# A change to a kernel

A Trainium2 kernel in raw Bass. Each change is traced through the code before it is run; then its result is given, and at the end why.

## The inputs

The reference program's inputs, by name, type and shape:

~~~text
x: float32 [4, 256, 256]
fside_BxSxS_0: float32 [4, 256, 256]
cond_512: float32 [4, 64]
L0_cond_w: float32 [256]
L0_cond_u: float32 [256]
L0_ffn_router: float32 [256, 8]
L0_ffn_w_up_gate: float32 [8, 256, 352]
L0_ffn_w_down: float32 [8, 176, 256]
L0_ffn_shared_w_up_gate: float32 [256, 1408]
L0_ffn_shared_w_down: float32 [704, 256]
L1_cond_w: float32 [256]
L1_cond_u: float32 [256]
L1_ffn_W_up: float32 [256, 256]
L1_ffn_W_down: float32 [256, 256]
L1_ffn_W_gate: float32 [8, 256]
L1_ffn_W_expert: float32 [256, 256]
~~~

## The kernel

This version passes the check below. Parts that the changes do not touch are left out, as marked.

~~~python
from contextlib import ExitStack
import concourse.bass as bass
from concourse import mybir
F32 = mybir.dt.float32
BF16 = mybir.dt.bfloat16
U32 = mybir.dt.uint32
ALU = mybir.AluOpType
ACT = mybir.ActivationFunctionType
AX = mybir.AxisListType
P = 128
B, T, C = 4, 256, 256
CH = C // P
NT = B * T // P
TB = T // P
E, CAP = 8, 320
I, J = 176, 704
IA = 112
IB = I - IA
JC = J // P
JR = J - JC * P
SLOTS = E * CAP
EXP30 = 10686474581524.463
ROUNDS = ((0, 2), (2, 3), (3, 4))
NCHUNK = JC + 1
SPLIT = 4
TURN_AT = {1: 6, 2: 11, 3: 16}
ROUTE_AT = (7, 11, 16)
RANK_AT = (8, 12, 17)
STEPS0_PER_CHUNK = 1
LN1_AT = 11
def adaln_ffn(nc, x_cm, x_tm, k_cm, cond, wu, router, sup, sdn, mup, mdn, l1w, l1e, out):
    slots_in = nc.dram_tensor("slots_in", (SLOTS, C), F32).ap()
    slots_out = nc.dram_tensor("slots_out", (SLOTS, C), F32).ap()
    with ExitStack() as ctx:
        def sb(name, shape, dt=F32):
            return ctx.enter_context(nc.sbuf_tensor(name, shape, dt))
        def sem(name):
            return ctx.enter_context(nc.semaphore(name))
        def sems(name, n):
            return [sem(f"{name}{i}") for i in range(n)]
        k = sb("k", [P, B, CH, T])
        xc = sb("xc", [P, B, CH, T])
        xt = sb("xt", [P, NT, C])
        ek = sb("ek", [P, B, CH, T])
        ekv = sb("ekv", [P, B, CH, T])
        euk = sb("euk", [P, 2, B, CH, T])
# ... lines 47 to 70 left out
        before = sb("before", [P, P], BF16)
        ones = sb("ones", [P, P], BF16)
        iota_e = sb("iota_e", [P, E])
        zero = sb("zero", [P, 512])
        gate_a = sb("gate_a", [P, 2, CAP])
        hid = sb("hid", [P, 2, NCHUNK, T])
        buf = sb("buf", [P, 2, 5, C])
        bufT = sb("bufT", [P, 2, CH, 2 * CAP])
        hidm = sb("hidm", [IA, 2, 2, CAP])
        outb = sb("outb", [P, 2, 3, C])
        got = ek[:].rearrange("p b c t -> p (b c t)").rearrange("p (k n d) -> p k n d", k=2, n=TB * 2)
        got2 = ekv[:].rearrange("p b c t -> p (b c t)").rearrange("p (k n d) -> p k n d", k=2, n=TB * 2)
        lg = sb("lg", [P, NT, E])
        lgm = sb("lgm", [P, NT, E])
        eq = sb("eq", [P, NT, E])
        cand = sb("cand", [P, 2, NT, E])
        oh = sb("oh", [P, 2, NT, E])
        hot = sb("hot", [P, NT, E], BF16)
        ohp = sb("ohp", [P, 2, NT, E])
        top = sb("top", [P, 2, NT])
        first = sb("first", [P, 2, NT])
        eidx = sb("eidx", [P, 2, NT])
        pos = sb("pos", [P, 2, NT])
        posc = sb("posc", [P, 2, NT])
        over = sb("over", [P, 2, NT])
        slot = sb("slot", [P, 2, NT])
        valid = sb("valid", [P, 2, NT])
        put_at = sb("put_at", [P, 2, NT], U32)
        get_at = sb("get_at", [P, 2, NT], U32)
        dtop = sb("dtop", [P, NT])
        dth = sb("dth", [P, NT])
        cw = sb("cw", [P, 2, NT])
        h1 = sb("h1", [P, 2, CH, T])
        hid1 = sb("hid1", [P, 2, CH, T])
# ... lines 105 to 108 left out
        def bank(name):
            return ctx.enter_context(nc.psum_tensor(name, [P, 512], F32))
# ... lines 111 to 121 left out
        for kind, _, j in chunks:
# ... lines 123 to 127 left out
        for l, b in exp_order:
            n_exp += CH + (l == 0) + ((l, b) == (0, 0))
            exp_count[l, b] = n_exp
        EXP0 = [exp_count[0, b] for b in range(B)]
        EXP1 = [exp_count[1, b] for b in range(B)]
        def chunk_before(c):
            need = 0
            for b_ in chunk_banks[c]:
                last = max((i for i in range(c) if b_ in chunk_banks[i]), default=-1)
                need = max(need, last + 1)
            return need
        ld_k, ld_x = sems("ld_k", B), sems("ld_x", B)
        ld_small, ld_cond, ld_router = sem("ld_small"), sem("ld_cond"), sem("ld_router")
        ld_sup, ld_sdn, ld_xt = sems("ld_sup", 3), sem("ld_sdn"), sem("ld_xt")
        ld_mup, ld_mdn = sems("ld_mup", 4), sem("ld_mdn")
        ld_l1 = sem("ld_l1")
        consts = sem("consts")
        zeroed = sem("zeroed")
        prep = sem("prep")
        exp_done = sem("exp_done")
        tanh_done = sem("tanh_done")
        vec = sem("vec")
        h0_ready = sem("h0_ready")
        htp_ready = sem("htp_ready")
        htok_ready = sem("htok_ready")
        lg_ready = sem("lg_ready")
        den_ready = sem("den_ready")
        ln_done = sem("ln_done")
        rec_ready = sem("rec_ready")
        hot_ready = sem("hot_ready")
        pos_ready = sem("pos_ready")
        dtop_ready = sem("dtop_ready")
        dth_ready = sem("dth_ready")
        put_ready = sem("put_ready")
        routed = sem("routed")
        up_ready = sem("up_ready")
# ... lines 164 to 189 left out
        def got_of(b, j, i):
            g = got if b < 2 else got2
            return g[:, j, (b % 2) * TB + i]
        def store_expert(sp, e):
            sp.wait_ge(mo_taken, 2 * (e + 1))
            rows = slots_out[e * CAP:(e + 1) * CAP]
            sp.dma_start(rows[0:2 * P].rearrange("(r p) d -> p r d", p=P), outb[:, e % 2, 0:2]).then_inc(written[e % 2], 16)
            sp.dma_start(rows[2 * P:CAP], outb[0:CAP - 2 * P, e % 2, 2]).then_inc(written[e % 2], 16)
        def ranks(pe, mm, r):
            b0, b1 = ROUNDS[r]
            n0, n1 = b0 * TB, b1 * TB
            pe.wait_ge(hot_ready, r + 1)
            dst = tp[1][:, 64 + n0 * E:64 + n1 * E]
            last = mm(dst, before[:], hot[:, n0:n1], True, n1 == 1)
            for n in range(n1 - 1):
                lo = max(n + 1, n0)
                last = mm(tp[1][:, 64 + lo * E:64 + n1 * E], ones[:], hot[:, n:n + 1].to_broadcast([P, n1 - lo, E]), False, n == n1 - 2)
            last.then_inc(pos_ready, 1)
        @block.sync
        def _(sp):
            sp.dma_start(wu_s[:], wu).then_inc(ld_small, 16)
            sp.dma_start(k[:, 0], k_cm[:, 0]).then_inc(ld_k[0], 16)
            sp.dma_start(cond_s[:], cond.unsqueeze(0).to_broadcast([P, B, 64])).then_inc(ld_cond, 16)
            sp.dma_start(xc[:, 0], x_cm[:, 0]).then_inc(ld_x[0], 16)
            sp.dma_start(turn[:, 0, P:], router[:, 0]).then_inc(ld_router, 16)
# ... lines 215 to 235 left out
            sp.dma_start(l1e_s[:], l1e).then_inc(ld_l1, 16)
            sp.wait_ge(scattered, 16 * 2 * NT)
            for q in range(E // 2):
                if q >= 2:
# ... lines 240 to 246 left out
            for n in range(NT):
                sp.wait_ge(y_done, n + 1)
                sp.dma_start(out[n * P:(n + 1) * P], xt[:, n]).then_inc(stored, 16)
            sp.wait_ge(stored, 16 * NT)
        @block.gpsimd
        def _(pool):
            nc.gpsimd.memset(zero[:], 0.0).then_inc(consts, 1)
            nc.gpsimd.memset(ident[:], 0.0).then_inc(consts, 1)
            nc.gpsimd.memset(ones[:], 1.0).then_inc(consts, 1)
            for e in range(E):
                nc.gpsimd.memset(iota_e[:, e:e + 1], float(e)).then_inc(consts, 1)
            pool.wait_ge(consts, 3 + E)
            nc.gpsimd.affine_select(out=ident[:], in_=ident[:], compare_op=ALU.not_equal, fill=1.0, base=0,
                                    pattern=[[-1, P]], channel_multiplier=1).then_inc(consts, 1)
            for c in range(CH):
                eye = turn[:, c, c * E:c * E + P]
                nc.gpsimd.affine_select(out=eye, in_=zero[:, 0:P], compare_op=ALU.not_equal, fill=1.0, base=0,
                                        pattern=[[-1, P]], channel_multiplier=1).then_inc(consts, 1)
            nc.gpsimd.affine_select(out=before[:], in_=ones[:], compare_op=ALU.is_ge, fill=0.0, base=-1,
                                    pattern=[[1, P]], channel_multiplier=-1).then_inc(consts, 1)
            def cap(a):
                nc.gpsimd.tensor_scalar(a, a, EXP30, 0.0, ALU.min, ALU.max).then_inc(prep, 1)
            for b in range(B):
                pool.wait_ge(exp_done, EXP0[b])
                cap(ek[:, b])
                cap(euk[:, 0, b])
                pool.wait_ge(prep, 4 * b + 1)
                nc.gpsimd.tensor_tensor(ekv[:, b], ek[:, b], k[:, b], ALU.mult).then_inc(prep, 1)
                pool.wait_ge(prep, 4 * b + 2)
                if b >= 2:
                    pool.wait_ge(h0_ready, b - 1)
                nc.gpsimd.tensor_tensor(euv[:, b % 2], euk[:, 0, b], k[:, b], ALU.mult).then_inc(prep, 1)
            for b in range(B):
                pool.wait_ge(exp_done, EXP1[b])
                cap(euk[:, 1, b])
                pool.wait_ge(prep, 4 * B + 2 * b + 1)
                nc.gpsimd.tensor_tensor(k[:, b], euk[:, 1, b], k[:, b], ALU.mult).then_inc(prep, 1)
            pool.wait_ge(zeroed, 160)
            for r, (b0, b1) in enumerate(ROUNDS):
                pool.wait_ge(put_ready, r + 1)
                pool.wait_ge(htok_ready, b1 * TB)
                for n in range(b0 * TB, b1 * TB):
                    for j in range(2):
                        nc.gpsimd.indirect_dma_start(
                            out=slots_in, out_offset=bass.IndirectOffsetOnAxis(ap=put_at[:, j, n:n + 1], axis=0),
                            in_=htok[:, n], in_offset=None, bounds_check=SLOTS - 1, oob_is_err=False).then_inc(scattered, 16)
            pool.wait_ge(written[0], 32 * (E // 2))
            pool.wait_ge(written[1], 32 * (E // 2))
            pool.wait_ge(q1_ready, B)
            pool.wait_ge(routed, len(ROUNDS))
            for b in range(B):
                for i in range(TB):
                    for j in range(2):
                        nc.gpsimd.indirect_dma_start(
                            out=got_of(b, j, i), out_offset=None, in_=slots_out,
                            in_offset=bass.IndirectOffsetOnAxis(ap=get_at[:, j, b * TB + i:b * TB + i + 1], axis=0)).then_inc(gathered[b], 16)
        @block.scalar
        def _(act):
            act.wait_ge(ld_small, 16)
            nc.scalar.activation(ew[:, 0], wu_s[:, 0:2], ACT.Exp).then_inc(exp_done, 1)
            act.wait_ge(exp_done, 1)
            nc.scalar.activation(ew[:, 1], ew[:, 0], ACT.Exp, scale=-1.0).then_inc(exp_done, 1)
            def exps(l, b):
                if l == 0:
                    act.wait_ge(ld_k[b], 16)
                    nc.scalar.activation(ek[:, b], k[:, b], ACT.Exp).then_inc(exp_done, 1)
                for c in range(CH):
                    nc.scalar.activation(euk[:, l, b, c], k[:, b, c], ACT.Exp, bias=wu_s[:, 2 + l, c:c + 1]).then_inc(exp_done, 1)
                if (l, b) == (0, 0):
                    act.wait_ge(vec, 1)
                    nc.scalar.activation(gate_t[:, 0], zsum[:], ACT.Exp, scale=-1.0).then_inc(exp_done, 1)
            def guess0():
                act.wait_ge(den_ready, 1)
                nc.scalar.activation(rden[:], df[:], ACT.Ln).then_inc(ln_done, 1)
                act.wait_ge(ln_done, 1)
                nc.scalar.activation(rden[:], rden[:], ACT.Exp, scale=-1.0).then_inc(rec_ready, 1)
            def guess1():
                act.wait_ge(den_ready, 2 * B)
                nc.scalar.activation(euk[:, 1], ek[:], ACT.Ln).then_inc(ln_done, 1)
                act.wait_ge(ln_done, 2)
                nc.scalar.activation(euk[:, 1], euk[:, 1], ACT.Exp, scale=-1.0).then_inc(rec_ready, 1)
            def tanh_x(b):
                act.wait_ge(ld_x[b], 16)
                nc.scalar.activation(xc[:, b], xc[:, b], ACT.Tanh, scale=0.5).then_inc(tanh_done, 1)
# ... lines 331 to 337 left out
            def turned(b):
                act.wait_ge(htp_ready, b + 1)
                for i in range(TB):
                    rows = tp[i][:, 0:2 * (P + E)].rearrange("p (c d) -> p c d", d=P + E)[:, :, 0:P]
                    nc.scalar.copy(htok[:, b * TB + i].rearrange("p (c d) -> p c d", d=P), rows).then_inc(htok_ready, 1)
                for i in range(TB):
                    nc.scalar.copy(lg[:, b * TB + i], tp[i][:, P:P + E]).then_inc(lg_ready, 1)
            def silu(c):
                act.wait_ge(up_ready, c + 1)
# ... lines 347 to 357 left out
                else:
                    src, dst = bank0[P - IB:P, 0:CAP], gate_a[0:IB, c % 2]
                nc.scalar.activation(dst, src, ACT.Silu).then_inc(silu_ready, 1)
            def take_bufT(q):
                for i in range(3):
                    act.wait_ge(btp_ready, 3 * q + i + 1)
                    n = min(2, 5 - 2 * i)
                    dst = bufT[:, q % 2, :, 2 * i * P:(2 * i + n) * P]
                    src = tp[(3 * q + i) % 2][:, 0:n * CH * P].rearrange("p (c s) -> p c s", c=CH)
                    nc.scalar.copy(dst, src).then_inc(bufT_ready, 1)
            def take_out(e):
                if e >= 2:
                    act.wait_ge(written[e % 2], 32 * (e // 2))
                act.wait_ge(mo_ready, 2 * e + 1)
                nc.scalar.copy(outb[:, e % 2, 0:2], dn[0][:].rearrange("p (r d) -> p r d", r=2)).then_inc(mo_taken, 1)
                act.wait_ge(mo_ready, 2 * e + 2)
                nc.scalar.copy(outb[0:CAP - 2 * P, e % 2, 2], dn[1][0:CAP - 2 * P, 0:C]).then_inc(mo_taken, 1)
            turned(0)
            for c in range(nearly):
# ... lines 377 to 380 left out
                for r, (b0, b1) in enumerate(ROUNDS):
                    if c == ROUTE_AT[r]:
                        act.wait_ge(dtop_ready, r + 1)
                        nc.scalar.activation(dth[:, b0 * TB:b1 * TB], dtop[:, b0 * TB:b1 * TB], ACT.Tanh, scale=0.5).then_inc(dth_ready, 1)
            take_bufT(0)
            for e in range(E):
# ... lines 387 to 397 left out
            def tanh_x1(b):
                act.wait_ge(x1T_ready, b + 1)
                if b >= 2:
                    act.wait_ge(ex_ready, b - 1)
                nc.scalar.activation(h1[:, b % 2], tp[b % 2][:].rearrange("p (c t) -> p c t", c=CH), ACT.Tanh, scale=0.5).then_inc(tanh1_done, 1)
# ... lines 403 to 413 left out
        def _(v):
            ticks = [0]
            def tick(ins):
                ticks[0] += 1
                ins.then_inc(vec, 1)
                return ticks[0]
            def after(n):
                v.wait_ge(vec, n)
            v.wait_ge(ld_cond, 16)
            tick(nc.vector.reduce_sum(zsum[:], cond_s[:], AX.X))
            tick(nc.vector.memset(nb[:, :, T:T + 1], 0.0))
            tick(nc.vector.memset(db[:, :, T:T + 1], 0.0))
            v.wait_ge(exp_done, exp_count[0, 0])
            after(tick(nc.vector.tensor_scalar(gate_t[:, 1], gate_t[:, 0], 1.0, None, ALU.add)))
            after(tick(nc.vector.reciprocal(gate_t[:, 2], gate_t[:, 1])))
# ... lines 429 to 431 left out
            for l in range(2):
                for b in range(B):
                    n = tick(nc.vector.tensor_scalar(decay[:, l, b], ew[:, 1, l], halfp[:, b:b + 1], None, ALU.mult))
            after(n)
            def scans(src, fwd, bwd, dec, b):
                for c in range(CH):
                    d = dec[c].to_broadcast([P, T])
                    tick(nc.vector.tensor_tensor_scan(fwd[:, c], d, src[:, b, c], 0.0, ALU.mult, ALU.add))
                    n = tick(nc.vector.tensor_tensor_scan(rev(bwd[:, c, 0:T]), d, rev(src[:, b, c]), 0.0, ALU.mult, ALU.add))
                after(n)
            def both_ways(fwd, bwd, dec):
                for c in range(CH):
                    n = tick(nc.vector.scalar_tensor_tensor(out=fwd[:, c], in0=bwd[:, c, 1:T + 1], scalar=dec[c],
                                                            in1=fwd[:, c], op0=ALU.mult, op1=ALU.add))
                after(n)
            def newton(den, r0):
                after(tick(nc.vector.tensor_tensor(den, den, r0, ALU.mult)))
                after(tick(nc.vector.scalar_tensor_tensor(out=den, in0=den, scalar=-2.0, in1=r0, op0=ALU.add, op1=ALU.mult)))
            def wkv(l, b, step):
                eu = euk[:, l, b]
                dec = [decay[:, l, b, c:c + 1] for c in range(CH)]
                den, num = (df[:], nf[:]) if l == 0 else (ek[:, b], ekv[:, b])
                pooled = 4 * b if l == 0 else 4 * B + 2 * b
                if step == 0:
                    if l == 0:
                        v.wait_ge(prep, pooled + 1)
                    scans(ek, df, db, dec, b)
                elif step == 1:
                    both_ways(df, db, dec)
                    v.wait_ge(prep, pooled + (2 if l == 0 else 1))
                    after(tick(nc.vector.tensor_tensor(df[:], eu, df[:], ALU.add)))
                    nc.vector.tensor_scalar(den, df[:], 1e-8, None, ALU.max).then_inc(den_ready, 1)
                elif step == 2:
                    if l == 0:
                        v.wait_ge(prep, pooled + 3)
                    scans(ekv, nf, nb, dec, b)
                    both_ways(nf, nb, dec)
                elif step == 3:
                    v.wait_ge(prep, pooled + (4 if l == 0 else 2))
                    after(tick(nc.vector.tensor_tensor(num, nf[:], euv[:, b % 2] if l == 0 else k[:, b], ALU.add)))
                    if l == 0 and b == 0:
                        v.wait_ge(rec_ready, 1)
                        newton(den, rden[:])
                    elif l == 0:
                        v.wait_ge(den_ready, b + 1)
                        after(tick(nc.vector.reciprocal(den, den)))
                elif l == 0:
                    scale = noscale if b == 0 else oscale
                    after(tick(nc.vector.scalar_tensor_tensor(out=nf[:], in0=nf[:], scalar=scale[:, b:b + 1],
                                                              in1=df[:], op0=ALU.mult, op1=ALU.mult)))
                    v.wait_ge(tanh_done, b + 1)
                    nc.vector.scalar_tensor_tensor(out=xc[:, b], in0=xc[:, b], scalar=1.0, in1=nf[:],
                                                   op0=ALU.add, op1=ALU.mult).then_inc(h0_ready, 1)
                    v.wait_ge(h0_ready, b + 1)
                else:
                    if b == 0:
                        v.wait_ge(rec_ready, 2)
                    newton(den, eu)
                    nc.vector.scalar_tensor_tensor(out=eu, in0=num, scalar=noscale[:, b:b + 1],
                                                   in1=den, op0=ALU.mult, op1=ALU.mult).then_inc(q1_ready, 1)
                    v.wait_ge(q1_ready, b + 1)
            def hidden(c):
                v.wait_ge(silu_ready, c + 1)
                banks = [hb[i] for i in chunk_banks[c]]
                kind, b, j = chunks[c]
                if kind == "shared":
                    if b >= 2:
                        v.wait_ge(sh_ready, b - 1)
                    if j < JC:
                        up, g, dst = banks[0][:, T:2 * T], gate_a[:, c % 2, 0:T], hid[:, b % 2, j]
                    else:
                        up, g, dst = banks[0][0:JR, 0:T], gate_a[0:JR, c % 2, 0:T], hid[0:JR, b % 2, j]
                else:
                    e = b
                    if e >= 2:
                        v.wait_ge(mo_ready, 2 * (e - 1))
                    if j == 0:
                        up, g, dst = banks[1][0:IA, 0:CAP], gate_a[0:IA, c % 2], hidm[:, e % 2, 0]
                    else:
                        up, g, dst = banks[0][0:IB, 0:CAP], gate_a[0:IB, c % 2], hidm[0:IB, e % 2, 1]
                nc.vector.tensor_tensor(dst, up, g, ALU.mult).then_inc(hid_ready, 1)
            def take_shared(b):
                v.wait_ge(sh_ready, b + 1)
                if b == 0:
                    v.wait_ge(ld_xt, 16)
                t = xt[:, b * TB:(b + 1) * TB]
                nc.vector.tensor_tensor(t, dn[b % 2][:].rearrange("p (n d) -> p n d", n=TB), t, ALU.add).then_inc(sh_taken, 1)
            def route(r):
                b0, b1 = ROUNDS[r]
                s = slice(b0 * TB, b1 * TB)
                n = (b1 - b0) * TB
                iota = iota_e[:].unsqueeze(1).to_broadcast([P, n, E])
                wide = lambda a: a.unsqueeze(2).to_broadcast([P, n, E])
                if r == 0:
                    v.wait_ge(consts, 7 + E)
                v.wait_ge(lg_ready, b1 * TB)
                for j, src in enumerate((lg, lgm)):
                    after(tick(nc.vector.tensor_reduce(top[:, j, s], src[:, s], AX.X, ALU.max)))
                    after(tick(nc.vector.tensor_tensor(eq[:, s], src[:, s], wide(top[:, j, s]), ALU.is_equal)))
                    after(tick(nc.vector.scalar_tensor_tensor(out=cand[:, j, s], in0=eq[:, s], scalar=-float(E), in1=iota,
                                                              op0=ALU.mult, op1=ALU.add)))
                    after(tick(nc.vector.tensor_reduce(first[:, j, s], cand[:, j, s], AX.X, ALU.min)))
                    after(tick(nc.vector.tensor_tensor(oh[:, j, s], cand[:, j, s], wide(first[:, j, s]), ALU.is_equal)))
                    if j == 0:
                        after(tick(nc.vector.scalar_tensor_tensor(out=lgm[:, s], in0=oh[:, 0, s], scalar=-3e38, in1=lg[:, s],
                                                                  op0=ALU.mult, op1=ALU.add)))
                nc.vector.tensor_tensor(hot[:, s], oh[:, 0, s], oh[:, 1, s], ALU.add).then_inc(hot_ready, 1)
                nc.vector.tensor_tensor(dtop[:, s], top[:, 0, s], top[:, 1, s], ALU.subtract).then_inc(dtop_ready, 1)
                tick(nc.vector.tensor_scalar(eidx[:, :, s], first[:, :, s], float(E), None, ALU.add))
            def place(r):
                b0, b1 = ROUNDS[r]
                s = slice(b0 * TB, b1 * TB)
                v.wait_ge(pos_ready, r + 1)
                counts = tp[0][:, s.start * E:s.stop * E].rearrange("p (n e) -> p n e", e=E)
                tick(nc.vector.tensor_tensor(ohp[:, 0, s], counts, oh[:, 0, s], ALU.mult))
                after(tick(nc.vector.tensor_tensor(ohp[:, 1, s], counts, oh[:, 1, s], ALU.mult)))
                after(tick(nc.vector.tensor_reduce(pos[:, :, s], ohp[:, :, s], AX.X, ALU.add)))
                tick(nc.vector.scalar_tensor_tensor(out=slot[:, :, s], in0=eidx[:, :, s], scalar=float(CAP), in1=pos[:, :, s],
                                                    op0=ALU.mult, op1=ALU.add))
                after(tick(nc.vector.tensor_scalar(over[:, :, s], pos[:, :, s], float(CAP), float(2 * SLOTS), ALU.is_ge, ALU.mult)))
                nc.vector.tensor_tensor(put_at[:, :, s], slot[:, :, s], over[:, :, s], ALU.add).then_inc(put_ready, 1)
                tick(nc.vector.tensor_scalar(posc[:, :, s], pos[:, :, s], float(CAP - 1), None, ALU.min))
                after(tick(nc.vector.tensor_scalar(valid[:, :, s], pos[:, :, s], float(CAP), None, ALU.is_lt)))
                tick(nc.vector.scalar_tensor_tensor(out=get_at[:, :, s], in0=eidx[:, :, s], scalar=float(CAP), in1=posc[:, :, s],
                                                    op0=ALU.mult, op1=ALU.add))
                v.wait_ge(dth_ready, r + 1)
                tick(nc.vector.tensor_scalar(cw[:, 0, s], dth[:, s], 0.5, 0.5, ALU.mult, ALU.add))
                after(tick(nc.vector.tensor_scalar(cw[:, 1, s], dth[:, s], -0.5, 0.5, ALU.mult, ALU.add)))
                nc.vector.tensor_tensor(cw[:, :, s], cw[:, :, s], valid[:, :, s], ALU.mult).then_inc(routed, 1)
            for step in range(5):
                wkv(0, 0, step)
            steps0 = [(0, b, i) for b in range(1, B) for i in range(5)]
            steps1 = [(1, b, i) for b in range(B) for i in range(4)]
            last1 = [(1, b, 4) for b in range(B)]
            for c in range(nearly):
                hidden(c)
                for r in range(len(ROUNDS)):
                    if c == ROUTE_AT[r]:
                        route(r)
                    if c == RANK_AT[r]:
                        place(r)
                if steps0:
                    wkv(*steps0.pop(0))
                elif c > RANK_AT[-1]:
                    wkv(*steps1.pop(0))
                if c < (B - 1) * NCHUNK and c % NCHUNK == NCHUNK - 1:
                    take_shared(c // NCHUNK)
            for c in range(nearly, nlate):
                hidden(c)
                if steps1:
                    wkv(*steps1.pop(0))
                    if steps1 and c % 2 == 0:
                        wkv(*steps1.pop(0))
                elif c - nearly > LN1_AT and last1:
                    wkv(*last1.pop(0))
            for c in range(nlate, nchunks):
                hidden(c)
            def combine(b):
                v.wait_ge(gathered[b], 16 * 2 * TB)
                if b == 0:
                    v.wait_ge(routed, len(ROUNDS))
                v.wait_ge(sh_taken, b + 1)
                for i in range(TB):
                    n_ = b * TB + i
                    n = tick(nc.vector.scalar_tensor_tensor(out=xt[:, n_], in0=got_of(b, 0, i), scalar=cw[:, 0, n_:n_ + 1],
                                                            in1=xt[:, n_], op0=ALU.mult, op1=ALU.add))
                after(n)
                for i in range(TB):
                    n_ = b * TB + i
                    nc.vector.scalar_tensor_tensor(out=xt[:, n_], in0=got_of(b, 1, i), scalar=cw[:, 1, n_:n_ + 1],
                                                   in1=xt[:, n_], op0=ALU.mult, op1=ALU.add).then_inc(x1_ready, 1)
            def gate_x1(b):
                v.wait_ge(tanh1_done, b + 1)
                nc.vector.scalar_tensor_tensor(out=h1[:, b % 2], in0=h1[:, b % 2], scalar=1.0, in1=euk[:, 1, b],
                                               op0=ALU.add, op1=ALU.mult).then_inc(h1_ready, 1)
            combine(0)
            gate_x1(0)
            take_shared(B - 1)
            combine(1)
            for b in range(B):
# ... lines 612 to 616 left out
                after(n)
                nc.vector.tensor_tensor(dtop1[:, b], top1[:, b, :, 0], top1[:, b, :, 1], ALU.subtract).then_inc(dtop1_ready, 1)
                if b + 2 < B:
                    combine(b + 2)
# ... lines 621 to 630 left out
                for i in range(TB):
                    n_ = b * TB + i
                    v.wait_ge(y_ready, n_ + 1)
                    nc.vector.tensor_tensor(xt[:, n_], dn[i][:, 0:C], xt[:, n_], ALU.add).then_inc(y_done, 1)
        @block.tensor
        def _(pe):
            def mm(dst, w, m, first, last):
                return nc.tensor.matmul(dst, w, m, start=first, stop=last)
            def turn_rows(b):
                pe.wait_ge(h0_ready, b + 1)
                if b >= 1:
                    pe.wait_ge(lg_ready, b * TB)
                for r in range(1, len(ROUNDS)):
                    if b == ROUNDS[r][0]:
                        pe.wait_ge(put_ready, r)
                for i in range(TB):
                    for c in range(CH):
                        at = c * P
                        last = nc.tensor.matmul(tp[i][:, at:at + P + E], xc[:, b, c, i * P:(i + 1) * P], turn[:, c],
                                                start=c == 0, stop=c == CH - 1, skip_group_check=True)
                last.then_inc(htp_ready, 1)
            def shared_up(u):
                _, b, j = chunks[u]
# ... lines 654 to 658 left out
                for half in range(2 if j < JC else 1):
                    for c in range(CH):
                        wcols = 2 * P if j < JC else 2 * JR
                        at = j * CH * 2 * P + c * wcols + half * P
                        last = mm(bank_[:, half * T:half * T + T], sup_s[:, at:at + P], xc[:, b, c], c == 0, c == CH - 1)
                last.then_inc(up_ready, 1)
            def shared_down(b):
                if b == 0:
                    pe.wait_ge(ld_sdn, 32)
                pe.wait_ge(hid_ready, (b + 1) * NCHUNK if b < B - 1 else nchunks)
                if b >= 2:
                    pe.wait_ge(sh_taken, b - 1)
                if b == B - 1:
                    pe.wait_ge(mo_taken, 2 * E)
                for i in range(TB):
                    for j in range(NCHUNK):
                        rows = P if j < JC else JR
                        last = mm(dn[b % 2][:, i * C:(i + 1) * C], hid[0:rows, b % 2, j, i * P:(i + 1) * P], sdn_s[0:rows, j],
                                  j == 0, j == NCHUNK - 1)
                last.then_inc(sh_ready, 1)
            def ranks(r):
                b0, b1 = ROUNDS[r]
                n0, n1 = b0 * TB, b1 * TB
                pe.wait_ge(hot_ready, r + 1)
                pe.wait_ge(lg_ready, b1 * TB)
                mm(tp[0][:, n0 * E:n1 * E], before[:], hot[:, n0:n1], True, n1 == 1)
                for n in range(n1 - 1):
                    lo = max(n + 1, n0)
                    last = mm(tp[0][:, lo * E:n1 * E], ones[:], hot[:, n:n + 1].to_broadcast([P, n1 - lo, E]), False, n == n1 - 2)
                last.then_inc(pos_ready, 1)
            pe.wait_ge(consts, 7 + E)
            pe.wait_ge(ld_router, 32)
            turn_rows(0)
            for u in range(nearly):
                for b, at in TURN_AT.items():
                    if u == at:
                        turn_rows(b)
                shared_up(u)
                for r in range(len(ROUNDS)):
                    if u == RANK_AT[r]:
                        ranks(r)
                if u < (B - 1) * NCHUNK and u % NCHUNK == NCHUNK - 1:
                    shared_down(u // NCHUNK)
            def slots_T(q):
                pe.wait_ge(ld_buf[q], 16)
                for i in range(3):
                    t = 3 * q + i
                    if t >= 2:
                        pe.wait_ge(bufT_ready, t - 1)
                    else:
                        pe.wait_ge(routed, len(ROUNDS))
                    n = min(2, 5 - 2 * i)
                    for c in range(CH):
                        for s in range(n):
                            at = (c * n + s) * P
                            last = nc.tensor.transpose(tp[t % 2][:, at:at + P], buf[:, q % 2, 2 * i + s, c * P:(c + 1) * P], ident[:])
                    last.then_inc(btp_ready, 1)
            def expert_up(e):
                if e % 2 == 0:
                    pe.wait_ge(ld_mup[e // 2], 16)
                pe.wait_ge(bufT_ready, 3 * (e // 2) + 3)
                for j in range(2):
                    u = nearly + 2 * e + j
                    pe.wait_ge(hid_ready, chunk_before(u))
                    for half in range(2 - j):
                        at, m = (half * IA, IA) if j == 0 else (2 * IA, 2 * IB)
                        for c in range(CH):
                            last = mm(hb[chunk_banks[u][half]][0:m, 0:CAP], mup_s[:, e, c, at:at + m],
                                      bufT[:, (e // 2) % 2, c, (e % 2) * CAP:(e % 2 + 1) * CAP], c == 0, c == CH - 1)
                    last.then_inc(up_ready, 1)
            def expert_down(e):
                if e == 0:
# ... lines 731 to 733 left out
                for r in range(3):
                    m = min(P, CAP - r * P)
                    if e >= 1 and r != 1:
                        pe.wait_ge(mo_taken, 2 * (e - 1) + (1 if r == 0 else 2))
                    for j, rows in enumerate((IA, IB)):
                        last = mm(dn[r // 2][0:m, (r % 2) * C:(r % 2 + 1) * C], hidm[0:rows, e % 2, j, r * P:r * P + m],
                                  mdn_s[0:rows, e, j], j == 0, j == 1)
                    if r >= 1:
                        last.then_inc(mo_ready, 1)
            slots_T(0)
            for e in range(E):
# ... lines 745 to 752 left out
            def turn_x1(b):
                if b >= 2:
                    pe.wait_ge(tanh1_done, b - 1)
                for i in range(TB):
                    pe.wait_ge(x1_ready, b * TB + i + 1)
                    for c in range(CH):
                        last = nc.tensor.transpose(tp[b % 2][:, c * T + i * P:c * T + (i + 1) * P], xt[:, b * TB + i, c * P:(c + 1) * P], ident[:])
                last.then_inc(x1T_ready, 1)
            pe.wait_ge(ld_l1, 32)
            pe.wait_ge(bufT_ready, 3 * (E // 2))
            turn_x1(0)
            shared_down(B - 1)
            for b in range(B):
# ... lines 766 to 768 left out
                for o in range(CH):
                    for c in range(CH):
                        last = mm(hb[b % 2][:, o * T:(o + 1) * T], l1_s[:, 0, c, o * P:(o + 1) * P], h1[:, b % 2, c], c == 0, c == CH - 1)
                last.then_inc(up1_ready, 1)
                if b + 1 < B:
                    turn_x1(b + 1)
# ... lines 775 to 778 left out
                for i in range(TB):
                    for c in range(CH):
                        last = mm(hb[2 + i][:, 0:C + E], h1[:, b % 2, c, i * P:(i + 1) * P], l1e_s[:, c], c == 0, c == CH - 1)
                last.then_inc(ex_ready, 1)
                pe.wait_ge(relu_done, b + 1)
                for i in range(TB):
                    for c in range(CH):
                        last = mm(dn[i][:, 0:C], hid1[:, b % 2, c, i * P:(i + 1) * P], l1_s[:, 1, c], c == 0, c == CH - 1)
                    last.then_inc(y_ready, 1)
def rev(a):
    return a[:, ::-1]
# ... lines 790 to 793 left out
    def channels(a):
        return a.transpose(2, 0, 1).reshape(CH, P, B, T).transpose(1, 2, 0, 3)
    def rows(w):
        return w.reshape(CH, P, -1).transpose(1, 0, 2)
# ... lines 798 to 817 left out
def kernel(**inputs):
    import numpy as np
    import concourse.bacc as bacc
    from concourse.bass_utils import run_bass_kernel_spmd
    arrays = {n: np.ascontiguousarray(a) for n, a in _lay_out(**{n: np.asarray(a) for n, a in inputs.items()}).items()}
    nc = bacc.Bacc("TRN2", target_bir_lowering=False, num_devices=1)
    args = {n: nc.dram_tensor(n, a.shape, F32, kind="ExternalInput").ap() for n, a in arrays.items()}
    out = nc.dram_tensor("out", (B * T, C), F32, kind="ExternalOutput").ap()
    adaln_ffn(nc, **args, out=out)
    r = run_bass_kernel_spmd(nc, [arrays], core_ids=[0])
    return r.results[0]["out"].reshape(B, T, C)
~~~

## The check

Each version is built for the chip and then run in the instruction-level simulator with its race detector on. The run must end, and the outputs must be finite and agree with the reference within bounds. A version can fail by a data race, a semaphore race, a deadlock, NaN or inf, wrong values, a read of memory that it has not written, or a refusal by the build. The simulator fills memory that was never written with NaN and refuses most reads of bytes that still belong to an earlier tile.

## Change 1, to the kernel above

~~~diff
--- before.py
+++ after.py
@@ -26,7 +26,9 @@
 TURN_AT = {1: 6, 2: 11, 3: 16}
 ROUTE_AT = (7, 11, 16)
 RANK_AT = (8, 12, 17)
-STEPS0_PER_CHUNK = 1
+STEPS0 = (1, 1, 1, 1, 1, 0, 1, 2, 1, 1, 1, 1, 1, 2)
+CAP1_AT = (4, 8, 12, 14)
+DOWN_BEHIND = (7, 13, 19)
 LN1_AT = 11
 def adaln_ffn(nc, x_cm, x_tm, k_cm, cond, wu, router, sup, sdn, mup, mdn, l1w, l1e, out):
     slots_in = nc.dram_tensor("slots_in", (SLOTS, C), F32).ap()
@@ -81,14 +83,11 @@
         got = ek[:].rearrange("p b c t -> p (b c t)").rearrange("p (k n d) -> p k n d", k=2, n=TB * 2)
         got2 = ekv[:].rearrange("p b c t -> p (b c t)").rearrange("p (k n d) -> p k n d", k=2, n=TB * 2)
         lg = sb("lg", [P, NT, E])
-        lgm = sb("lgm", [P, NT, E])
-        eq = sb("eq", [P, NT, E])
-        cand = sb("cand", [P, 2, NT, E])
+        top8 = sb("top8", [P, NT, 8])
+        idx8 = sb("idx8", [P, NT, 8], U32)
         oh = sb("oh", [P, 2, NT, E])
         hot = sb("hot", [P, NT, E], BF16)
         ohp = sb("ohp", [P, 2, NT, E])
-        top = sb("top", [P, 2, NT])
-        first = sb("first", [P, 2, NT])
         eidx = sb("eidx", [P, 2, NT])
         pos = sb("pos", [P, 2, NT])
         posc = sb("posc", [P, 2, NT])
@@ -143,6 +142,7 @@
         ld_l1 = sem("ld_l1")
         consts = sem("consts")
         zeroed = sem("zeroed")
+        capped = sem("capped")
         prep = sem("prep")
         exp_done = sem("exp_done")
         tanh_done = sem("tanh_done")
@@ -264,22 +264,15 @@
                                         pattern=[[-1, P]], channel_multiplier=1).then_inc(consts, 1)
             nc.gpsimd.affine_select(out=before[:], in_=ones[:], compare_op=ALU.is_ge, fill=0.0, base=-1,
                                     pattern=[[1, P]], channel_multiplier=-1).then_inc(consts, 1)
-            def cap(a):
-                nc.gpsimd.tensor_scalar(a, a, EXP30, 0.0, ALU.min, ALU.max).then_inc(prep, 1)
             for b in range(B):
-                pool.wait_ge(exp_done, EXP0[b])
-                cap(ek[:, b])
-                cap(euk[:, 0, b])
-                pool.wait_ge(prep, 4 * b + 1)
+                pool.wait_ge(capped, b + 1)
                 nc.gpsimd.tensor_tensor(ekv[:, b], ek[:, b], k[:, b], ALU.mult).then_inc(prep, 1)
-                pool.wait_ge(prep, 4 * b + 2)
                 if b >= 2:
                     pool.wait_ge(h0_ready, b - 1)
                 nc.gpsimd.tensor_tensor(euv[:, b % 2], euk[:, 0, b], k[:, b], ALU.mult).then_inc(prep, 1)
             for b in range(B):
-                pool.wait_ge(exp_done, EXP1[b])
-                cap(euk[:, 1, b])
-                pool.wait_ge(prep, 4 * B + 2 * b + 1)
+                pool.wait_ge(capped, B + b + 1)
+                pool.wait_ge(prep, 2 * B)
                 nc.gpsimd.tensor_tensor(k[:, b], euk[:, 1, b], k[:, b], ALU.mult).then_inc(prep, 1)
             pool.wait_ge(zeroed, 160)
             for r, (b0, b1) in enumerate(ROUNDS):
@@ -293,7 +286,7 @@
             pool.wait_ge(written[0], 32 * (E // 2))
             pool.wait_ge(written[1], 32 * (E // 2))
             pool.wait_ge(q1_ready, B)
-            pool.wait_ge(routed, len(ROUNDS))
+            pool.wait_ge(routed, 1)
             for b in range(B):
                 for i in range(TB):
                     for j in range(2):
@@ -444,6 +437,14 @@
                     n = tick(nc.vector.scalar_tensor_tensor(out=fwd[:, c], in0=bwd[:, c, 1:T + 1], scalar=dec[c],
                                                             in1=fwd[:, c], op0=ALU.mult, op1=ALU.add))
                 after(n)
+            def cap(l, b):
+                if l == 0:
+                    v.wait_ge(exp_done, EXP0[b])
+                    tick(nc.vector.tensor_scalar(ek[:, b], ek[:, b], EXP30, None, ALU.min))
+                else:
+                    v.wait_ge(exp_done, EXP1[b])
+                nc.vector.tensor_scalar(euk[:, l, b], euk[:, l, b], EXP30, None, ALU.min).then_inc(capped, 1)
+                v.wait_ge(capped, l * B + b + 1)
             def newton(den, r0):
                 after(tick(nc.vector.tensor_tensor(den, den, r0, ALU.mult)))
                 after(tick(nc.vector.scalar_tensor_tensor(out=den, in0=den, scalar=-2.0, in1=r0, op0=ALU.add, op1=ALU.mult)))
@@ -451,23 +452,24 @@
                 eu = euk[:, l, b]
                 dec = [decay[:, l, b, c:c + 1] for c in range(CH)]
                 den, num = (df[:], nf[:]) if l == 0 else (ek[:, b], ekv[:, b])
-                pooled = 4 * b if l == 0 else 4 * B + 2 * b
+                pooled = 2 * (b + 1) if l == 0 else 2 * B + b + 1
                 if step == 0:
-                    if l == 0:
-                        v.wait_ge(prep, pooled + 1)
+                    if l == 0 and b == 0:
+                        cap(0, 0)
                     scans(ek, df, db, dec, b)
+                    if l == 0 and b + 1 < B:
+                        cap(0, b + 1)
                 elif step == 1:
                     both_ways(df, db, dec)
-                    v.wait_ge(prep, pooled + (2 if l == 0 else 1))
                     after(tick(nc.vector.tensor_tensor(df[:], eu, df[:], ALU.add)))
                     nc.vector.tensor_scalar(den, df[:], 1e-8, None, ALU.max).then_inc(den_ready, 1)
                 elif step == 2:
                     if l == 0:
-                        v.wait_ge(prep, pooled + 3)
+                        v.wait_ge(prep, pooled - 1)
                     scans(ekv, nf, nb, dec, b)
                     both_ways(nf, nb, dec)
                 elif step == 3:
-                    v.wait_ge(prep, pooled + (4 if l == 0 else 2))
+                    v.wait_ge(prep, pooled)
                     after(tick(nc.vector.tensor_tensor(num, nf[:], euv[:, b % 2] if l == 0 else k[:, b], ALU.add)))
                     if l == 0 and b == 0:
                         v.wait_ge(rec_ready, 1)
@@ -520,44 +522,44 @@
                 b0, b1 = ROUNDS[r]
                 s = slice(b0 * TB, b1 * TB)
                 n = (b1 - b0) * TB
-                iota = iota_e[:].unsqueeze(1).to_broadcast([P, n, E])
-                wide = lambda a: a.unsqueeze(2).to_broadcast([P, n, E])
                 if r == 0:
                     v.wait_ge(consts, 7 + E)
-                v.wait_ge(lg_ready, b1 * TB)
-                for j, src in enumerate((lg, lgm)):
-                    after(tick(nc.vector.tensor_reduce(top[:, j, s], src[:, s], AX.X, ALU.max)))
-                    after(tick(nc.vector.tensor_tensor(eq[:, s], src[:, s], wide(top[:, j, s]), ALU.is_equal)))
-                    after(tick(nc.vector.scalar_tensor_tensor(out=cand[:, j, s], in0=eq[:, s], scalar=-float(E), in1=iota,
-                                                              op0=ALU.mult, op1=ALU.add)))
-                    after(tick(nc.vector.tensor_reduce(first[:, j, s], cand[:, j, s], AX.X, ALU.min)))
-                    after(tick(nc.vector.tensor_tensor(oh[:, j, s], cand[:, j, s], wide(first[:, j, s]), ALU.is_equal)))
-                    if j == 0:
-                        after(tick(nc.vector.scalar_tensor_tensor(out=lgm[:, s], in0=oh[:, 0, s], scalar=-3e38, in1=lg[:, s],
-                                                                  op0=ALU.mult, op1=ALU.add)))
+                for i in range(s.start, s.stop):
+                    v.wait_ge(lg_ready, i + 1)
+                    last = tick(nc.vector.max(top8[:, i], lg[:, i]))
+                after(last)
+                for i in range(s.start, s.stop):
+                    last = tick(nc.vector.max_index(idx8[:, i], top8[:, i], lg[:, i]))
+                nc.vector.tensor_tensor(dtop[:, s], top8[:, s, 0], top8[:, s, 1], ALU.subtract).then_inc(dtop_ready, 1)
+                after(last)
+                after(tick(nc.vector.tensor_copy(eidx[:, :, s], idx8[:, s, 0:2].rearrange("p n j -> p j n"))))
+                iota = iota_e[:].unsqueeze(1).to_broadcast([P, n, E])
+                for j in range(2):
+                    last = tick(nc.vector.tensor_tensor(oh[:, j, s], eidx[:, j, s].unsqueeze(2).to_broadcast([P, n, E]), iota, ALU.is_equal))
+                after(last)
                 nc.vector.tensor_tensor(hot[:, s], oh[:, 0, s], oh[:, 1, s], ALU.add).then_inc(hot_ready, 1)
-                nc.vector.tensor_tensor(dtop[:, s], top[:, 0, s], top[:, 1, s], ALU.subtract).then_inc(dtop_ready, 1)
-                tick(nc.vector.tensor_scalar(eidx[:, :, s], first[:, :, s], float(E), None, ALU.add))
             def place(r):
                 b0, b1 = ROUNDS[r]
                 s = slice(b0 * TB, b1 * TB)
                 v.wait_ge(pos_ready, r + 1)
                 counts = tp[0][:, s.start * E:s.stop * E].rearrange("p (n e) -> p n e", e=E)
-                tick(nc.vector.tensor_tensor(ohp[:, 0, s], counts, oh[:, 0, s], ALU.mult))
-                after(tick(nc.vector.tensor_tensor(ohp[:, 1, s], counts, oh[:, 1, s], ALU.mult)))
+                for j in range(2):
+                    last = tick(nc.vector.tensor_tensor(ohp[:, j, s], counts, oh[:, j, s], ALU.mult))
+                after(last)
                 after(tick(nc.vector.tensor_reduce(pos[:, :, s], ohp[:, :, s], AX.X, ALU.add)))
                 tick(nc.vector.scalar_tensor_tensor(out=slot[:, :, s], in0=eidx[:, :, s], scalar=float(CAP), in1=pos[:, :, s],
                                                     op0=ALU.mult, op1=ALU.add))
                 after(tick(nc.vector.tensor_scalar(over[:, :, s], pos[:, :, s], float(CAP), float(2 * SLOTS), ALU.is_ge, ALU.mult)))
                 nc.vector.tensor_tensor(put_at[:, :, s], slot[:, :, s], over[:, :, s], ALU.add).then_inc(put_ready, 1)
-                tick(nc.vector.tensor_scalar(posc[:, :, s], pos[:, :, s], float(CAP - 1), None, ALU.min))
-                after(tick(nc.vector.tensor_scalar(valid[:, :, s], pos[:, :, s], float(CAP), None, ALU.is_lt)))
-                tick(nc.vector.scalar_tensor_tensor(out=get_at[:, :, s], in0=eidx[:, :, s], scalar=float(CAP), in1=posc[:, :, s],
+            def fetch():
+                tick(nc.vector.tensor_scalar(posc[:], pos[:], float(CAP - 1), None, ALU.min))
+                after(tick(nc.vector.tensor_scalar(valid[:], pos[:], float(CAP), None, ALU.is_lt)))
+                tick(nc.vector.scalar_tensor_tensor(out=get_at[:], in0=eidx[:], scalar=float(CAP), in1=posc[:],
                                                     op0=ALU.mult, op1=ALU.add))
-                v.wait_ge(dth_ready, r + 1)
-                tick(nc.vector.tensor_scalar(cw[:, 0, s], dth[:, s], 0.5, 0.5, ALU.mult, ALU.add))
-                after(tick(nc.vector.tensor_scalar(cw[:, 1, s], dth[:, s], -0.5, 0.5, ALU.mult, ALU.add)))
-                nc.vector.tensor_tensor(cw[:, :, s], cw[:, :, s], valid[:, :, s], ALU.mult).then_inc(routed, 1)
+                v.wait_ge(dth_ready, len(ROUNDS))
+                tick(nc.vector.tensor_scalar(cw[:, 0], dth[:], 0.5, 0.5, ALU.mult, ALU.add))
+                after(tick(nc.vector.tensor_scalar(cw[:, 1], dth[:], -0.5, 0.5, ALU.mult, ALU.add)))
+                nc.vector.tensor_tensor(cw[:], cw[:], valid[:], ALU.mult).then_inc(routed, 1)
             for step in range(5):
                 wkv(0, 0, step)
             steps0 = [(0, b, i) for b in range(1, B) for i in range(5)]
@@ -570,12 +572,16 @@
                         route(r)
                     if c == RANK_AT[r]:
                         place(r)
-                if steps0:
+                    if c == RANK_AT[r] + 1 and r == len(ROUNDS) - 1:
+                        fetch()
+                for _ in range(STEPS0[c] if c < len(STEPS0) else 0):
                     wkv(*steps0.pop(0))
-                elif c > RANK_AT[-1]:
+                if c in CAP1_AT:
+                    cap(1, CAP1_AT.index(c))
+                if not steps0 and c > RANK_AT[-1]:
                     wkv(*steps1.pop(0))
-                if c < (B - 1) * NCHUNK and c % NCHUNK == NCHUNK - 1:
-                    take_shared(c // NCHUNK)
+                if c in DOWN_BEHIND:
+                    take_shared(DOWN_BEHIND.index(c))
             for c in range(nearly, nlate):
                 hidden(c)
                 if steps1:
@@ -589,7 +595,7 @@
             def combine(b):
                 v.wait_ge(gathered[b], 16 * 2 * TB)
                 if b == 0:
-                    v.wait_ge(routed, len(ROUNDS))
+                    v.wait_ge(routed, 1)
                 v.wait_ge(sh_taken, b + 1)
                 for i in range(TB):
                     n_ = b * TB + i
@@ -697,8 +703,8 @@
                 for r in range(len(ROUNDS)):
                     if u == RANK_AT[r]:
                         ranks(r)
-                if u < (B - 1) * NCHUNK and u % NCHUNK == NCHUNK - 1:
-                    shared_down(u // NCHUNK)
+                if u in DOWN_BEHIND:
+                    shared_down(DOWN_BEHIND.index(u))
             def slots_T(q):
                 pe.wait_ge(ld_buf[q], 16)
                 for i in range(3):
@@ -706,7 +712,7 @@
                     if t >= 2:
                         pe.wait_ge(bufT_ready, t - 1)
                     else:
-                        pe.wait_ge(routed, len(ROUNDS))
+                        pe.wait_ge(put_ready, len(ROUNDS))
                     n = min(2, 5 - 2 * i)
                     for c in range(CH):
                         for s in range(n):
~~~

### Trace

1. Hunks in order.
 - Constants: `STEPS0`, `CAP1_AT`, `DOWN_BEHIND` replace `STEPS0_PER_CHUNK`.
 - Buffers: `lgm`, `eq`, `cand`, `top`, `first` go; `top8`, `idx8` (U32) come.
 - Semaphore `capped` is new.
 - GpSimd: the `cap` calls go, with their waits on `exp_done` and `prep`. The multiplies wait on `capped`, the second loop also on `prep` 2B = 8.
 - Gathers and `combine` wait for `routed` 1.
 - Vector gets `cap(l, b)`. `wkv` has new `prep` numbers and calls `cap` in step 0.
 - `route` uses `max` and `max_index`; the tail of `place` becomes `fetch`.
 - Main Vector loop: `STEPS0[c]` steps, `cap(1, ·)` at 4, 8, 12, 14, `take_shared` at 7, 13, 19.
 - TensorE: `shared_down` at the same chunks; `slots_T` waits for `put_ready` 3.

2. Space. `lgm`, `eq` (64 fp32 each) and `cand` (128), with `top` and `first` (16 each), free more than `top8` and `idx8` (64 words each) take. Closed.

3. `prep` numbers. GpSimd now posts two per b in the first loop: `ekv` at 2b+1, `euv` at 2b+2. `wkv` has `pooled = 2 * (b + 1)`, step 2 waits for `pooled - 1` = 2b+1, and step 3 for 2b+2. For b=0 that is 1 and 2; for b=3, 7 and 8. For l=1, `2 * B + b + 1` gives 9 to 12, matching the `k[:, b]` products. The numbers agree.

4. STEPS0 by hand. The sum is 5 + 0 + 1 + 2 + 5 + 2 = 15, the length of `steps0`. Chunks 0 to 4 run (0,1,0) to (0,1,4). Chunk 5 runs none. Chunk 6 runs (0,2,0), chunk 7 steps 1 and 2, chunk 8 step 3, chunk 9 step 4. Chunks 10, 11 and 12 run (0,3,0), (0,3,1) and (0,3,2), and chunk 13 runs steps 3 and 4. Taken alone, `TURN_AT` needs `h0_ready` 2, 3, 4 at u = 6, 11, 16, and the Vector places them at c = 4, 9, 13. No pop from an empty list occurs.

5. Who increments `capped`, and in what order? Only `cap` does:
 `nc.vector.tensor_scalar(euk[:, l, b], ...).then_inc(capped, 1)`
 `v.wait_ge(capped, l * B + b + 1)`
 The waited value assumes the order (0,0), (0,1), (0,2), (0,3), (1,0), ... The calls are tested against it next.
 - `wkv(0, 0, 0)`: `cap(0, 0)` makes the count 1 and waits for 1. After the scans `cap(0, 1)` makes 2 and waits for 2.
 - c=0: (0,1,0) calls `cap(0, 2)`: count 3, wait 3.
 - c=1, 2, 3: steps 1 to 3 of b=1, with no `cap` call.
 - c=4: (0,1,4), then `if c in CAP1_AT` calls `cap(1, 0)`: count 4, wait for 1*4 + 0 + 1 = 5.
 `cap(0, 3)` is reached only from (0,2,0), which step 4 put at c=6.

6. Can the fifth increment come from elsewhere? GpSimd only waits on `capped`; ScalarE, TensorE and the DMA queue in the printed code never increment it. The next increment, `cap(0, 3)`, stands behind the unmet wait in the Vector's own stream. The Vector therefore stops at c=4 with `capped` at 4 and the wait at 5. No timing changes this, since the wait and all increments belong to one engine. The omitted Vector lines 429 to 431 precede the scan helpers, and the later ones lie in the layer after `combine`; `cap` is newly named in this diff, so they do not post to `capped`.

7. Does GpSimd meet another fault before that stop? With the count at 4, its b=3 pass goes through `pool.wait_ge(capped, 4)` although `cap(0, 3)` has not run. It then multiplies uncapped `ek[:, 3]`. The increment of `cap(1, 0)` followed `exp_done` reaching EXP1[0]; `exp_order` is left out, so whether that covers the exponentials of (0,3) is not shown. If all l=0 entries come first, the read is ordered after the ScalarE write. The conflicting in-place minimum of `cap(0, 3)` would be a race with this read, but it never issues. GpSimd then finds `h0_ready` 2 met by c=4, finishes b=3 and stops at `capped` 5 itself.

8. Remaining engines. TensorE reaches u=7 at most and waits in `shared_down(0)` for `hid_ready` 6, while the Vector has issued only five `hidden` calls. ScalarE and the sync queue wait behind them. Nothing releases the Vector.

9. Routing operands. `max` on `lg[:, i]` takes 8 values into 8, and `max_index` writes eight U32 after `after(last)`. `dtop` reads only `top8`, whose writes are already waited for. The `eidx` copy follows the wait on the indices, and `oh` the wait on `eidx`. The U32 to fp32 copy is exact for 0 to 7, as the Trainium skill's vector engine page gives fp32 arithmetic exact below 2^24. Closed by those waits.

10. `slots_T`. The new wait `put_ready` 3 comes after the `ohp` products have read `tp[0]`, because each `put_at` depends on them through `after`. `ranks(2)` has already waited for `lg_ready` 8, which protects `tp[1]`. Closed.

11. `shared_down` at 7, 13, 19. `hidden(12)` needs `sh_ready` 1 from u=7, and a b=3 chunk needs `sh_ready` 2 from u=13; both are earlier in TensorE's stream. `nearly` is set in omitted lines, so c=19 cannot be confirmed, and the finding does not need it.

12. Weighing. The stop at `cap(1, 0)` is certain on every schedule. The early release of GpSimd's b=3 pass is a second symptom of the same order mismatch. The forecast is a deadlock at Vector chunk 4: `capped` stays at 4 under a wait for 5.

Verdict before the run: it deadlocks (chance of passing: 2 in 100).

### Result

The version deadlocked.

~~~text
DeadlockException: Deadlock detected!
simulate(): machine quiescent with 42 timeline(s) still parked — deadlock:
  core 0 I-1242: parked on SemWait { wait: SyncWait { sync_type: semaphore, id: 144, ant_name: Some("hid_ready"), wait_mode: sem_ge_imm, wait_value: Some(6), wait_reg: None }, receive_overhead_ns: 29 }
  core 0 I-176: parked on SemWait { wait: SyncWait { sync_type: semaphore, id: 124, ant_name: Some("capped"), wait_mode: sem_ge_imm, wait_value: Some(5), wait_reg: None }, receive_overhead_ns: 8 }
  core 0 I-369: parked on SemWait { wait: SyncWait { sync_type: semaphore, id: 144, ant_name: Some("hid_ready"), wait_mode: sem_ge_imm, wait_value: Some(6), wait_reg: None }, receive_overhead_ns: 8 }
[cut]
~~~

## Trying a fix

Step 5 of the trace found this: I-176's wait for `capped` 5 is the value of `cap(1, 0)`, and I-1242 and I-369, parked at `hid_ready` 6, follow. The first `CAP1_AT` entry must name chunk 6, where `cap(0, 3)` runs earlier in the body.

~~~diff
--- before.py
+++ after.py
@@ -28,5 +28,5 @@
 RANK_AT = (8, 12, 17)
 STEPS0 = (1, 1, 1, 1, 1, 0, 1, 2, 1, 1, 1, 1, 1, 2)
-CAP1_AT = (4, 8, 12, 14)
+CAP1_AT = (6, 8, 12, 14)
 DOWN_BEHIND = (7, 13, 19)
 LN1_AT = 11
~~~

At chunk 6 the step loop runs `wkv(0, 2, 0)`, so `cap(0, 3)` posts 4 before `cap(1, 0)` posts 5; chunks 8, 12 and 14 then give 6, 7 and 8. GpSimd's thresholds name the same calls. The wait on `EXP1[0]` only moves later. What remains is a second fault hidden behind chunk 4, perhaps in left-out ScalarE lines or in the new routing, which has not yet run. A pass is likelier than not. Chance of passing: 80 in 100.

The patched version passed the check.

The pass confirms that the entry 6 cures the fault without adding a wait; the patched version was not run on a chip. It gives up only the earlier place of `cap(1, 0)`, now two chunks later. "must name chunk 6" is too strict: 7 also stands after `cap(0, 3)` and before `cap(1, 1)`. The message names no engine for I-176, and GpSimd's `pool.wait_ge(capped, B + b + 1)` has the same value for b=0.

## Why change 1 failed

The deciding rule: the count that a wait asks for must be reachable by increments that do not stand behind that wait. Before the change, GpSimd's two loops ran every l=0 `cap` ahead of every l=1 `cap`, so program order fixed the counts. On a chip the failing order would hang too; the Trainium skill's debugging-hangs page names an unsatisfiable set of semaphore waits as a usual cause.

The trace in hindsight. The forecast of a deadlock at Vector chunk 4 was right. Steps 5 and 6 decided it, by the running count and by closing the other sources of `capped`. Step 6 calls `cap` newly named in this diff, but GpSimd had a `cap` before; the semaphore `capped` is what is new, so the left-out lines, which the change does not touch, cannot post to it. Step 7's second symptom, GpSimd's b=3 pass released before `cap(0, 3)`, is absent from the patched version, where `cap(0, 3)` supplies the fourth increment. The run reported a deadlock, not a race from that pass. Step 11 left chunk 19 open because `nearly` is unprinted; the patched version keeps `DOWN_BEHIND = (7, 13, 19)` and passes in the simulator.

To carry over. When calls that share one counting semaphore are placed in one engine's stream by separate schedule tables, list them in issue order and compare each waited value, computed from the indices, with the running count at that call.
